# A change to a kernel

A Trainium2 kernel in Tile. Each change is traced through the code before it is run; then its result is given, and at the end why.

## The reference

~~~python
import numpy as np
import jax
import jax.numpy as jnp
def _softmax(x, axis=-1):
    return jax.nn.softmax(x, axis=axis)
def _gelu(x):
    return jax.nn.gelu(x, approximate=True)
def _silu(x):
    return jax.nn.silu(x)
def _sigmoid(x):
    return jax.nn.sigmoid(x)
def _layernorm(x, axis=-1, eps=1e-5):
    m = jnp.mean(x, axis=axis, keepdims=True)
    v = jnp.var(x, axis=axis, keepdims=True)
    return (x - m) / jnp.sqrt(v + eps)
def _scatter_add(tgt, idx, src, axis=0):
    return tgt.at[idx].add(src)
def _segment_sum(src, seg, n):
    return jax.ops.segment_sum(src, seg, n)
kernel_name = 'mk_gnn_preln_d1_gnn_64_194223'
def setup_inputs(seed: int = 0):
    np.random.seed(seed)
    _w = jnp.asarray
    def _rec_inputs():
        import jax
        import jax.numpy as jnp
        _gk = jax.random.key(seed)
        x = -0.000202 + 1 * jax.random.normal(jax.random.fold_in(_gk, 1), (100000, 64), jnp.float32)
        _s = jax.random.randint(jax.random.fold_in(_gk, 2), (1600000,), 0, 100000, jnp.int32)
        _d = jax.random.randint(jax.random.fold_in(_gk, 3), (1600000,), 0, 100000, jnp.int32)
        _loop = jnp.arange(100000, dtype=jnp.int32)
        src = jnp.concatenate([_s, _d, _loop])
        dst = jnp.concatenate([_d, _s, _loop])
        _o = jnp.argsort(dst, stable=True)
        src = src[_o]
        dst = dst[_o]
        return x, src, dst
    x, src, dst = _rec_inputs()
    def _L0_gnn_setup():
        import jax, jax.numpy as jnp
        import numpy as np
        V = 100000
        E = 1600000
        C_IN = 64
        C_OUT = 64
        key = jax.random.key(seed)
        k1, k2, k3, k4, k5 = jax.random.split(key, 5)
        features = jax.random.normal(k1, (V, C_IN), dtype=jnp.float32)
        src = jax.random.randint(k2, (E,), 0, V, dtype=jnp.int32)
        tgt = jnp.sort(jax.random.randint(k3, (E,), 0, V, dtype=jnp.int32))
        W = jax.random.normal(k4, (C_OUT, 2 * C_IN), dtype=jnp.float32) * (1.0 / np.sqrt(2 * C_IN))
        b = jax.random.normal(k5, (C_OUT,), dtype=jnp.float32) * 0.01
        return {'features': features, 'src': src, 'tgt': tgt, 'W': W, 'b': b}
    _L0_gnn_all = _L0_gnn_setup()
    _L0_gnn_in = {k: v for k, v in _L0_gnn_all.items() if k in ('W', 'b', )}
    del _L0_gnn_all
    return {
        "x": x,
        "src": src,
        "dst": dst,
        "L0_gnn_W": _L0_gnn_in["W"],
        "L0_gnn_b": _L0_gnn_in["b"],
    }
def reference(x, src, dst, L0_gnn_W, L0_gnn_b):
    import jax
    import jax.numpy as jnp
    def _L0_gnn_ref(features, src, tgt, W, b):
        import jax, jax.numpy as jnp
        import numpy as np
        V = 100000
        E = 1600000
        C_IN = 64
        C_OUT = 64
        num_v = features.shape[0]
        local = features[tgt]
        nbr = features[src]
        x = jnp.concatenate([local, nbr - local], axis=-1)
        y = jnp.einsum('ec,oc->eo', x, W) + b
        s = jax.ops.segment_sum(y, tgt, num_segments=num_v)
        cnt = jax.ops.segment_sum(jnp.ones((y.shape[0],), y.dtype), tgt, num_segments=num_v)
        cnt = cnt[:, None]
        return jnp.where(cnt > 0, s / jnp.maximum(cnt, 1.0), 0.0)
    h = jnp.maximum(_layernorm(x, axis=-1), 0.0)
    x = x + _L0_gnn_ref(h, src, dst, L0_gnn_W, L0_gnn_b)
    return x
~~~

## The kernel

This version passes the check below. Parts that the changes do not touch are left out, as marked.

~~~python
from contextlib import ExitStack, nullcontext
import numpy as np
import concourse.bacc as bacc
import concourse.bass as bass
import concourse.tile as tile
from concourse import mybir
from concourse._compat import with_exitstack
from concourse.bass import ds
from concourse.bass_utils import run_bass_kernel_spmd
from concourse.masks import make_identity
F32 = mybir.dt.float32
BF16 = mybir.dt.bfloat16
I32 = mybir.dt.int32
I16 = mybir.dt.int16
AF = mybir.ActivationFunctionType
ALU = mybir.AluOpType
AX = mybir.AxisListType
PSUM = bass.MemoryType.PSUM
DRAM = bass.MemoryType.DRAM
POOL = mybir.EngineType.Pool
SP = mybir.EngineType.SP
DVE = mybir.EngineType.DVE
P = 128
EPS = 1e-5
# ... lines 25 to 31 stand in the diff
LAG = 3
GATHER = 1230
STEP = 1300
GAP = 8
# ... lines 36 to 45 stand in the diff
SPILL = 128
PAD = 128
D = 4
NX = NT
BIAS = 0x30000000
END = 0x3A000000
H = 384
PIECE = 1536
COUNTS = 2
GAIN = 2.0 ** 40
PART = 1024
TG = 3
SUB = 8
def f32_of(bits):
    return float(np.array([bits], np.uint32).view(np.float32)[0])
def rows_of(v):
    return -(-(v + 2 * P) // (P * SUB)) * P * SUB
def nodes_per_step(npt):
    return max(t for t in range(4, 29, 4) if npt % t == 0)
def plan(v, e):
    wl = 1 << int(np.log2(82 * v / CH * 1.05))
    ew = wl - PAD
    turns = max(1, min((P // 2 - U0) // SB,
                       round((e - FIRST * CHUNK - 2 * U0 * ew) / (2 * SB * ew + KB * CHUNK))))
# ... lines 70 to 76 stand in the diff
    R, C = x.shape
    C1 = C + 1
    C3 = 3 * C
    CE = C3 + 1
    CT = C3 + 2
    NPT = R // P
    T = nodes_per_step(NPT)
    NW, EW = src_w.shape
    WL = EW + PAD
    SETS = NW // 2
    NCB = -(-V // CS)
    NHB = 2 * NCB
    CSH = CS // 2
    NS = NCB + NX
# ... lines 91 to 103 stand in the diff
    hb = dram.tile([R, C], F32, name="hb")
    h3 = dram.tile([RT, CT], BF16, name="h3")
    acc = dram.tile([R, C1], F32, name="acc")
    base_f = dram.tile([NMT, P], F32, name="base_f")
    base_i = dram.tile([NMT, P], I32, name="base_i")
    wb_d = dram.tile([NW, 1], I32, name="wb_d")
    ksort = dram.tile([NW * WL + NX * P, 1], I32, name="ksort")
    sr_d = dram.tile([SETS, NS, 2, P], I16, name="sr_d")
# ... lines 112 to 118 stand in the diff
    nc.gpsimd.iota(iota, pattern=[[1, P]], base=0, channel_multiplier=0,
                   allow_small_or_imprecise_dtypes=True)
    eps = consts.tile([P, 1], F32, name="eps")
    nc.vector.memset(eps, EPS)
    w_mean = consts.tile([P, 2, C], F32, name="w_mean")
    w_own = consts.tile([P, 2, C], F32, name="w_own")
    nc.vector.memset(w_mean, 0.0)
    nc.vector.memset(w_own, 0.0)
    for i in range(2):
        nc.sync.dma_start(w_own[i * C:i * C + C, i], wT[:C])
        nc.sync.dma_start(w_mean[i * C:i * C + C, i], wT[C:])
    nc.vector.tensor_sub(w_own, w_own, w_mean)
    base_b = consts.tile([P, NMT * P], F32, name="base_b")
    base_r = consts.tile([1, NMT * P], I32, name="base_r")
    pcol = consts.tile([P, 1], F32, name="pcol")
    nc.gpsimd.iota(pcol, pattern=[[0, 1]], base=0, channel_multiplier=1,
                   allow_small_or_imprecise_dtypes=True)
    wb_r = consts.tile([1, NW], I32, name="wb_r")
    turns = consts.tile([1, 2], I32, name="turns")
    ones = consts.tile([P, 1], F32, name="ones")
    nc.vector.memset(ones, 1.0)
    odd = consts.tile([P, 8], F32, name="odd")
    nc.vector.memset(odd, 0.0)
    x_v = x.rearrange("(p t) c -> p t c", p=P)
    hb_v = hb.rearrange("(p t) c -> p t c", p=P)
    h3_v = h3[:R].rearrange("(p t) c -> p t c", p=P)
# ... lines 145 to 162 stand in the diff
        xts = {}
        def load_x(t):
            if t < NPT:
                xts[t] = pre.tile([P, T, C], F32, name="xt", bufs=4)
                nc.sync.dma_start(xts[t], x_v[:, t:t + T])
        load_x(0)
        load_x(T)
        zeros = pre.tile([P, T, C1], F32, name="zeros", bufs=1)
        nc.gpsimd.memset(zeros, 0.0)
        for r in range(R, RT, P):
            n = min(P, RT - r)
            nc.scalar.dma_start(h3[r:r + n], zeros.rearrange("p t c -> p (t c)").bitcast(BF16)[:n, :CT])
        b_sb = pre.tile([P, C], F32, name="b_sb", bufs=1)
        nc.sync.dma_start(b_sb, b.to_broadcast([P, C]))
# ... lines 177 to 179 left out
        for i in range(3):
            nc.vector.tensor_copy(b_part, b_sb)
            nc.vector.tensor_sub(b_sb, b_sb, b_part)
            nc.vector.tensor_copy(b3[32 * i:32 * i + 1], b_part[32 * i:32 * i + 1, None, :].to_broadcast([1, 2, C]))
        ones3 = pre.tile([3 * 32, P], BF16, name="ones3", bufs=1)
        nc.vector.memset(ones3, 1.0)
        least = small.tile([P, NMT], F32, name="least", bufs=1)
        most = small.tile([P, NMT], F32, name="most", bufs=1)
        nc.vector.memset(least, 0.0)
        nc.vector.memset(most, 0.0)
        def bounds(m):
            n = min(P, NCH - m * P)
            d = pre.tile([P, CHUNK], I32, name="d")
            nc.sync.dma_start(d[:n], dst_p[m * P:m * P + n].rearrange("c p j -> c (p j)"))
            nc.vector.tensor_reduce(least[:n, m:m + 1], d[:n], axis=AX.X, op=ALU.min)
            if m == NMT - 1:
                nc.vector.scalar_tensor_tensor(d[:n], d[:n], float(V), d[:n], op0=ALU.is_lt, op1=ALU.mult)
            nc.vector.tensor_reduce(most[:n, m:m + 1], d[:n], axis=AX.X, op=ALU.max)
            if m < NMT - 1:
                return
            span = small.tile([P, NMT], F32, name="span", bufs=1)
            nc.vector.tensor_sub(span, most, least)
            nc.vector.tensor_reduce(odd[:, 0:1], span, axis=AX.X, op=ALU.max)
            nc.vector.tensor_scalar(odd[:, 0:1], odd[:, 0:1], float(P), None, op0=ALU.is_ge)
            l_ps = pre_ps.tile([NMT, P], F32, name="l_ps")
            nc.tensor.transpose(l_ps, least, ident)
            l_f = small.tile([NMT, P], F32, name="l_f", bufs=1)
# ... lines 207 to 213 left out
        for t in range(0, NPT, T):
            load_x(t + 2 * T)
            nc.sync.dma_start(acc_v[:, t:t + T], zeros)
            xt = xts.pop(t)
# ... lines 218 to 227 left out
            parts = pre.tile([P, T, CT], BF16, name="parts", bufs=3)
# ... lines 229 to 254 left out
    with tc.tile_pool(name="rows", bufs=5) as rows, \
            tc.tile_pool(name="index", bufs=2) as index, \
            tc.tile_pool(name="rows_ps", bufs=1, space=PSUM) as rows_ps:
        last = {}
        def number(at, engine, most):
            with tc.issue_after(last[engine].ins):
                return nc.values_load(at, engines=[engine], min_val=0, max_val=most)
        def behind():
            return tc.issue_after(last[DVE].ins) if DVE in last else nullcontext()
        later = []
        count = [0, 0]
        def add_later(due, add):
            later.append((count[0] + due, add))
        def add_now(all_of_them=False):
            while later and (all_of_them or (later[0][0] <= count[0] and count[0] - count[1] >= GAP)):
                later.pop(0)[1]()
                count[1] = count[0]
        def one_hot(out, numbers, n):
            shape = [out.shape[0], out.shape[1], n // D, D]
            nc.vector.tensor_tensor(out.rearrange("p k (a d) -> p k a d", d=D),
                                    numbers[:, :, None].to_broadcast(shape),
                                    upto[:shape[0], :n].rearrange("p (a d) -> p a d", d=D)[:, None].to_broadcast(shape),
                                    ALU.is_equal)
        def chunks(first, n, dynamic=None):
            def load(q):
                k = min(KG, n - q)
                at = slice(first + q, first + q + k) if dynamic is None else ds(dynamic + q, k)
                si = index.tile([P, KG, J], I32, name="si")
                nc.sync.dma_start(si[:, :k], src_p[at].rearrange("k p j -> p k j"))
                di = index.tile([P, KG, J], I32, name="di")
                nc.sync.dma_start(di[:, :k], dst_p[at].rearrange("k p j -> p k j"))
                rel = index.tile([P, KG, J], F32, name="rel", bufs=1)
                nc.vector.tensor_sub(rel[:, :k], di[:, :k], base_b[:, at][:, :, None].to_broadcast([P, k, J]))
# ... lines 288 to 294 stand in the diff
                if dynamic is None:
                    nc.gpsimd.indirect_dma_start(
                        out=acc, out_offset=bass.IndirectOffsetOnAxis(ap=rows_to, axis=0),
                        in_=sums, in_offset=None, compute_op=ALU.add)
                else:
                    at = number(base_r[0:1, ds(dynamic + q, 1)], POOL, V)
                    nc.gpsimd.dma_start(acc[ds(at, P)], sums, accum_op=ALU.add)
            ahead = load(0)
            before = None
            for q in range(n + 1):
                u = q % KG
                if q < n and u == 0:
                    si, near, to = ahead
                if q < n:
                    hot = rows.tile([P, J, P], BF16, name="hot", bufs=3)
                    nb = rows.tile([P, J, CT], BF16, name="nb")
                if before is not None:
                    ps = rows_ps.tile([P, CE], F32, name="ps")
                for j in range(J):
# ... lines 314 to 316 left out
                    if q < n:
                        last[POOL] = nc.gpsimd.indirect_dma_start(
                            out=nb[:, j], out_offset=None, in_=h3,
                            in_offset=bass.IndirectOffsetOnAxis(ap=si[:, u, j:j + 1], axis=0))
                        count[0] += 1
                    if before is not None:
                        nc.tensor.matmul(ps, lhsT=before[1][:, j], rhs=before[2][:, j, :CE], start=j == 0, stop=j == J - 1)
                    if q < n:
                        add_now()
                        yield
                if u == KG - 2 and q + 2 < n:
                    with behind():
                        ahead = load(q + 2)
                if before is not None:
                    sums = rows.tile([P, C1], F32, name="sums", bufs=LAG + 2)
                    with behind():
                        nc.vector.tensor_reduce(sums[:, :C], ps[:, :C3].rearrange("p (s c) -> p c s", s=3),
                                                axis=AX.X, op=ALU.add)
                        nc.vector.tensor_copy(sums[:, C:], ps[:, C3:])
                    add_later((LAG - 1) * J, lambda b=before[0], s=sums: addition(*b, s))
                if q < n:
                    before = ((q, to[:, u:u + 1]), hot, nb)
            add_now(True)
        def drain(events):
            for _ in events:
                pass
        def sort_windows(keys, piece, small, ps):
# ... lines 344 to 376 left out
            def merge(p, k):
# ... lines 378 to 395 left out
                parts = []
# ... lines 397 to 451 left out
            for t in range(len(tail) + 2 * regions):
                for i in range(regions):
                    q = t - 2 * i
                    if 0 <= q < len(tail):
                        if i < len(tail[q]):
# ... lines 457 to 459 left out
                            while due >= 1.0 and nth < NHB and around(nth + 1).stop <= ready:
                                count_next()
                                due -= 1.0
                            yield 2.083 * n + 290
                        if q == len(tail) - 1:
                            ready = min(span * (i + 1), WL)
                            a = span * i
                            if a < WL:
                                nc.sync.dma_start(
                                    ksort[:NW * WL].rearrange("(w l) o -> w (l o)", w=NW)[:, a:ready],
                                    keys[:, a:ready].bitcast(I32))
            assert ready == WL
            end = piece.tile([NX, P], F32, name="end", bufs=1)
            nc.vector.memset(end, f32_of(END))
            nc.sync.dma_start(ksort[NW * WL:].rearrange("(x s) o -> x (s o)", x=NX), end.bitcast(I32))
            lo = piece.tile([NW, NHB + 2], F32, name="lo", bufs=1)
            nc.gpsimd.iota(lo.rearrange("w (c q) -> w c q", q=2), pattern=[[step, NCB + 1], [step // 2, 2]], base=-H,
                           channel_multiplier=0, allow_small_or_imprecise_dtypes=True)
            nc.vector.tensor_scalar(lo, lo, 0.0, float(WL - L), op0=ALU.max, op1=ALU.min)
            here = NHB - (NHB - nth) // 2
            for c in range(here + 1, NHB + 1):
                if nth < here:
                    count_next()
                last[DVE] = nc.vector.tensor_scalar(junk[:, 1], keys[:, around(c)], f32_of(BIAS + (c * CSH << 10)), None, op0=ALU.is_lt,
                                        op1=ALU.add, accum_out=pos[:, c:c + 1])
                yield 1050
            while nth < here:
                count_next()
            nc.vector.tensor_scalar(pos[:, 1:nth + 1], pos[:, 1:nth + 1], 0.5, L / 2, op0=ALU.mult, op1=ALU.add)
            edge = piece.tile([NW, 4, NHB], F32, name="edge", bufs=1)
            mid = pos[:, 1:NHB + 1]
            nc.vector.tensor_scalar(edge[:, 0], mid, float(L), None, op0=ALU.is_ge)
            nc.vector.tensor_scalar(edge[:, 1], mid, 0.0, None, op0=ALU.is_le)
            nc.vector.tensor_scalar(edge[:, 2], lo[:, 1:NHB + 1], 0.0, None, op0=ALU.is_gt)
            nc.vector.tensor_mul(edge[:, 1], edge[:, 1], edge[:, 2])
            nc.vector.tensor_add(mid, mid, lo[:, 1:NHB + 1])
            size = piece.tile([NW, NHB + 1], F32, name="size", bufs=1)
            nc.vector.tensor_sub(size, pos[:, 1:], pos[:, :NHB + 1])
            nc.vector.tensor_scalar(odd[:NW, 2:3], size[:, NHB:], float(NX * P), None, op0=ALU.is_gt)
            nc.vector.tensor_reduce(odd[:NW, 3:5], edge[:, :2], axis=AX.X, op=ALU.max)
            par = small.tile([NW, 2], F32, name="par", bufs=1)
            par_i = piece.tile([NW, 1], I32, name="par_i", bufs=1)
            nc.vector.tensor_copy(par_i, pcol[:NW])
# ... lines 503 to 509 stand in the diff
            for q in range(2):
                nc.vector.scalar_tensor_tensor(at[:, :NCB, q], size[:, :NHB].rearrange("w (c q) -> w c q", q=2)[:, :, 0],
                                               par[:, q:q + 1], pos[:, :NHB].rearrange("w (c q) -> w c q", q=2)[:, :, q],
                                               op0=ALU.mult, op1=ALU.add)
                for i in range(NX):
                    nc.vector.tensor_scalar(at[:, NCB + i, q:q + 1], pos[:, NHB:NHB + 1], float(i * P + q * KS), None,
                                            op0=ALU.add)
# ... lines 517 to 552 stand in the diff
                kf = piece.tile([NW, SL, 2, KS], I32, name="kf", bufs=2)
                for c in range(m):
                    for q in range(2):
                        last[POOL] = nc.gpsimd.indirect_dma_start(
                            out=kf[:, c, q], out_offset=None, in_=ksort,
                            in_offset=bass.IndirectOffsetOnAxis(ap=at_i[:, c0 + c, q:q + 1], axis=0))
                kf = kf.rearrange("w c q s -> w (c q) s")[:, :2 * m]
                sr = piece.tile([NW, 2 * SL, KS], I32, name="sr", bufs=1)[:, :2 * m]
# ... lines 561 to 566 stand in the diff
                    mine = s16.rearrange("(g i) (c q) s -> i g c q s", i=2, q=2)[i]
                    if mb:
                        for q in range(2):
                            nc.sync.dma_start(sr_d[:, c0:c0 + mb, i ^ q, q * KS:q * KS + KS], mine[:, :mb, q])
# ... lines 571 to 577 stand in the diff
                for c in range(0, m, n4):
                    n = min(n4, m - c)
                    t_ps = g_ps.tile([P, 512], F32, name="gp")
                    t_ps = t_ps[:, :n * NW].rearrange("p (c w) -> p c w", c=n)
                    for i in range(n):
                        nc.tensor.transpose(t_ps[:, i], df[:, c + i], ident[:NW, :NW])
                    for i in range(n):
                        for half in range(NH):
                            nc.scalar.activation(
                                dt[:, :, c + i, :, half],
                                t_ps[:, i].rearrange("p (g i) -> p g i", i=2)[:, :, :, None].to_broadcast([P, SETS, 2, D]),
                                AF.Copy, bias=-float(half * HALF))
                if m == SL:
                    nc.sync.dma_start(dt_d[c0 // SL].rearrange("p g i -> p (g i)"), dt.rearrange("p g c i h d -> p (g c i h d)"))
# ... lines 592 to 623 stand in the diff
            tabs, srs, dts, owns, beyond, ghots, dhots, gs = {}, {}, {}, {}, {}, {}, {}, {}
            def fetch(t):
                u, s = divmod(t, NE)
                if u >= n:
                    return
# ... lines 629 to 650 stand in the diff
                    nc.sync.dma_start(xs, xs_d[:, at])
                    xt = load.tile([P, 2 * NH, D], I16, name="xt", bufs=2)
                    nc.sync.dma_start(xt.rearrange("p i d -> p (i d)"), xt_d[:, at].rearrange("s w i -> s (w i)"))
                    rows_x = load.tile([P, 2, CT], BF16, name="rows_x", bufs=2)
                    beyond[u] = xs, xt, rows_x
                if s == (NE - 2 if late and u == 0 else NE // 3):
                    xs, xt, rows_x = beyond[u]
                    for i in range(2):
                        last[POOL] = nc.gpsimd.indirect_dma_start(
                            out=rows_x[:, i], out_offset=None, in_=h3,
                            in_offset=bass.IndirectOffsetOnAxis(ap=xs[:, i:i + 1], axis=0))
            def one_hots(t):
                u, s = divmod(t, NE)
                if u < n:
                    m = min(2, NS - s)
# ... lines 666 to 678 stand in the diff
                    if m < 2:
                        one_hot(dh[:, 1].rearrange("p i (h n) -> p (i h) n", h=NH), beyond[u][1], HALF)
                    for i in range(2):
                        ghots[t + i], dhots[t + i] = gh[:, i], dh[:, i]
            def pick(t):
                u, s = divmod(t, NE)
                if u < n and s < NS:
                    gp = g_ps.tile([P, 512], F32, name="gp")
                    gp = gp[:, :2 * CE].rearrange("p (i c) -> p i c", i=2)
# ... lines 688 to 698 stand in the diff
                    else:
                        nc.scalar.copy(gs[t], gp)
            def put(t):
                u, s = divmod(t, NE)
                for i in range(2):
                    for b in range(NT):
                        o = 2 * i + b // 2
                        nc.tensor.matmul(total[:, o, b % 2 * CE:b % 2 * CE + CE],
                                         lhsT=dhots[t][:, i, b * P:b * P + P],
                                         rhs=gs[t][:, i] if s < NS else beyond[u][2][:, i, :CE],
                                         start=s == 0 and b % 2 == 0, stop=s == NE - 1, skip_group_check=True)
                if s < NE - 1:
                    return
                whole = load.tile([P, NT, 2 * CE], F32, name="whole", bufs=1)
                for o in range(NT):
                    nc.scalar.copy(whole[:, o], total[:, o, :2 * CE])
                whole = whole.rearrange("p o (k c) -> p (o k) c", k=2)
                for i in range(2):
                    sums = load.tile([P, NT, C1], F32, name="wsums", bufs=4)
                    for b in range(NT):
                        nc.vector.tensor_reduce(sums[:, b, :C], whole[:, NT * i + b, :C3].rearrange("p (s c) -> p c s", s=3),
                                                axis=AX.X, op=ALU.add)
                    nc.vector.tensor_copy(sums[:, :, C:], whole[:, NT * i:NT * i + NT, C3:])
                    def addition(w=(base + u) * 2 + i, sums=sums):
                        at = number(wb_r[0:1, ds(w, 1)], POOL, V - CH)
                        nc.gpsimd.dma_start(acc[ds(at, CH)].rearrange("(b p) c -> p b c", p=P), sums, accum_op=ALU.add)
# ... lines 725 to 729 left out
            for t in range(0, n * NE, 2):
# ... lines 731 to 736 left out
                put(t + 1)
                yield
        slots = []
        with tc.tile_pool(name="few", bufs=1) as few:
            ev = chunks(0, PA)
            owed = 0.0
            def gathers(ns):
                nonlocal owed
                owed += ns
                while owed > 0:
                    next(ev, None)
                    owed -= GATHER
# ... lines 749 to 758 stand in the diff
            with tc.tile_pool(name="w_ps", bufs=1, space=PSUM) as wps:
                w_ps = wps.tile([1, P], F32, name="w_ps")
                nc.tensor.transpose(w_ps, worst, ident)
                w_all = few.tile([1, 1], F32, name="w_all")
                nc.vector.tensor_reduce(w_all, w_ps, axis=AX.X, op=ALU.max)
                nc.vector.tensor_copy(turns[:, 0:1], w_all)
                nc.vector.tensor_scalar_mul(turns[:, 1:2], w_all, float(NF))
            with tc.tile_pool(name="load", bufs=3) as load, tc.tile_pool(name="hots", bufs=3) as hots, \
                    tc.tile_pool(name="g_ps", bufs=2, space=PSUM) as g_ps, \
                    tc.tile_pool(name="a_ps", bufs=1, space=PSUM) as a_ps:
# ... lines 769 to 775 stand in the diff
                    gathers(2 * STEP)
                drain(ev)
                add_now(True)
                with tc.For_i(0, (SETS - U0) // SB, 1) as g:
                    ev = chunks(None, KB, PA + g * KB)
                    next(ev)
                    owed = 0.0
                    for _ in pairs(U0 + g * SB, SB):
                        owed += 2 * (KB * J - 1) / (SB * NE)
                        while owed > 0:
                            next(ev, None)
                            owed -= 1
                    drain(ev)
# ... lines 789 to 791 left out
    with tc.tile_pool(name="clear", bufs=1) as one:
# ... lines 793 to 797 left out
    with tc.tile_pool(name="any", bufs=2) as edge, tc.tile_pool(name="any_c", bufs=1) as one, \
            tc.tile_pool(name="any_ps", bufs=4, space=PSUM) as edge_ps:
        aside = one.tile([P, 1], F32, name="aside")
        nc.vector.tensor_scalar_add(aside, pcol, float(ASIDE))
        before = one.tile([P, P], F32, name="before")
        nc.vector.tensor_scalar(before, iota, pcol, None, op0=ALU.is_lt)
        with tc.For_i(0, n_slow, 1) as c:
            si = edge.tile([P, JA], I32, name="si")
            nc.sync.dma_start(si, src_a[ds(c, 1)].rearrange("o p j -> p (o j)"))
            di = edge.tile([P, JA], I32, name="di")
            nc.sync.dma_start(di, dst_a[ds(c, 1)].rearrange("o p j -> p (o j)"))
            dr = edge.tile([P, P, JA], I32, name="dr")
            nc.scalar.dma_start(dr.rearrange("q p j -> q (p j)"),
                                dst_a[ds(c, 1)].rearrange("o p j -> o (p j)").to_broadcast([P, P * JA]))
            nb = edge.tile([P, JA, CT], BF16, name="nb")
            for j in range(JA):
                nc.gpsimd.indirect_dma_start(
                    out=nb[:, j], out_offset=None, in_=h3,
                    in_offset=bass.IndirectOffsetOnAxis(ap=si[:, j:j + 1], axis=0))
            same = edge.tile([P, JA, P], BF16, name="same")
# ... lines 818 to 821 left out
            first = edge.tile([P, JA], F32, name="first")
            nc.vector.tensor_reduce(first, prior, axis=AX.X, op=ALU.add)
            nc.vector.tensor_scalar(first, first, 0.0, None, op0=ALU.is_equal)
            to = edge.tile([P, JA], F32, name="to")
# ... lines 826 to 832 left out
                sums = edge.tile([P, C1], F32, name="sums", bufs=4)
# ... lines 834 to 838 left out
    with tc.tile_pool(name="post", bufs=2) as post, tc.tile_pool(name="post_ps", bufs=2, space=PSUM) as post_ps:
# ... lines 840 to 842 left out
                loads[t] = tuple(post.tile([P, T, w], F32, name=name, bufs=3) for name, w in (("at", C1), ("ht", C), ("xo", C)))
# ... lines 844 to 847 left out
        for t in range(0, NPT, T):
            load_all(t + 2 * T)
            at, ht, xo = loads.pop(t)
# ... lines 851 to 873 left out
def kernel(x, src, dst, L0_gnn_W, L0_gnn_b):
    x, src, dst = np.asarray(x), np.asarray(src), np.asarray(dst)
    V, C = x.shape
# ... lines 877 to 905 left out
~~~

## The check

Each version is built for the chip and then run in the instruction-level simulator with its race detector on. The run must end, and the outputs must be finite and agree with the reference within bounds. A version can fail by a data race, a semaphore race, a deadlock, NaN or inf, wrong values, a read of memory that it has not written, or a refusal by the build. The simulator fills memory that was never written with NaN and refuses most reads of bytes that still belong to an earlier tile. Tile gives a tile its slot at its first write; tiles of one tag take their slots in the order in which the code first writes them, while other ready work may be reordered; a deadlock over slots is found when the kernel is built.

## Change 1, to the kernel above

~~~diff
--- before.py
+++ after.py
@@ -25,7 +25,7 @@
 J = 28
 CHUNK = P * J
 SB = 19
-KB = 99
+KB = 102
 U0 = 3
 KG = 16
 JH = 14
@@ -36,10 +36,9 @@
 JA = 16
 CH = 512
 NT = CH // P
-KP = 109
-KQ = 112
-NB = 3
-CS = 2 * KP * NB
+CS = 640
+NB = CS // P
+KH = P // 2
 KS = P // 2
 HALF = 256
 NH = CH // HALF
@@ -70,7 +69,7 @@
     nw = 2 * (U0 + turns * SB)
     chunks = -(-(e - nw * ew) // CHUNK)
     return wl, nw, max(chunks, turns * KB)
-FIRST = 79
+FIRST = 71
 @with_exitstack
 def gnn_preln(ctx: ExitStack, tc, x, src_w, dst_w, src_p, dst_p, src_a, dst_a, wT, b, out, V, E):
     nc = tc.nc
@@ -91,13 +90,14 @@
     NE = NS + 1
     SL = 6
     AHEAD = 8
+    NTB = -(-NCB // TG)
     RT = max(R, NCB * CS)
     NCH = src_p.shape[0]
     PA = NCH - (SETS - U0) // SB * KB
     NMT = -(-NCH // P)
     NF = src_a.shape[0]
     ASIDE = V + P
-    assert NCB % TG == 0 and (NHB - 1) * CSH + KQ * NB <= RT
+    assert NT == 4 and NB == 5 and CSH == 2 * P + KH
     assert 2 * C == P and NS % 2 == 1 and NW <= P and PA >= 0
     consts = ctx.enter_context(tc.tile_pool(name="consts", bufs=1))
     dram = ctx.enter_context(tc.tile_pool(name="dram", bufs=1, space=DRAM))
@@ -112,7 +112,7 @@
     dt_d = dram.tile([-(-NS // SL), P, SETS, SL * 2 * NH * D], I16, name="dt_d")
     xs_d = dram.tile([SPILL, NW], I32, name="xs_d")
     xt_d = dram.tile([SPILL, NW, NH * D], I16, name="xt_d")
-    tables = dram.tile([NCB // TG, KQ, TG * 2, NB * CT], BF16, name="tables")
+    tables = dram.tile([NTB, P, TG, NB * CT], BF16, name="tables")
     ident = consts.tile([P, P], F32, name="ident")
     make_identity(nc, ident)
     iota = consts.tile([P, P], F32, name="iota")
@@ -145,18 +145,16 @@
     acc_v = acc.rearrange("(p t) c -> p t c", p=P)
     out_v = out.rearrange("(p t) c -> p t c", p=P)
     cps = ctx.enter_context(tc.tile_pool(name="cps", bufs=1, space=PSUM))
-    c32 = cps.tile([P, (NB * P + HALF) // 2], I32, name="c32")
+    c32 = cps.tile([P, (NT * P + HALF) // 2], I32, name="c32")
     with tc.tile_pool(name="c16s", bufs=1) as c16s:
-        c16_s = c16s.tile([P, NB * P + HALF], I16, name="c16_s")
-        nc.gpsimd.iota(c16_s[:, :NB * P].rearrange("p (b s) -> p b s", b=NB), pattern=[[1, NB], [0, P]], base=0,
-                       channel_multiplier=NB)
-        nc.gpsimd.iota(c16_s[:, NB * P:], pattern=[[1, HALF]], base=0, channel_multiplier=0)
+        c16_s = c16s.tile([P, NT * P + HALF], I16, name="c16_s")
+        nc.gpsimd.iota(c16_s[:, :NT * P].rearrange("p (b s) -> p b s", b=NT), pattern=[[P, NT], [0, P]], base=0,
+                       channel_multiplier=1)
+        nc.gpsimd.iota(c16_s[:, NT * P:], pattern=[[1, HALF]], base=0, channel_multiplier=0)
         nc.vector.tensor_scalar(c32, c16_s.bitcast(I32), 0, None, op0=ALU.bitwise_or)
     c16 = c32.bitcast(I16)
-    who = c16[:, :NB * P].rearrange("p (b s) -> p b s", b=NB)
-    upto = c16[:, NB * P:]
-    who_own = consts.tile([P, NT, P], I16, name="who_own")
-    nc.gpsimd.iota(who_own, pattern=[[1, NT], [0, P]], base=0, channel_multiplier=NT)
+    who = c16[:, :NT * P].rearrange("p (b s) -> p b s", b=NT)
+    upto = c16[:, NT * P:]
     with tc.tile_pool(name="pre", bufs=2) as pre, tc.tile_pool(name="small", bufs=4) as small, \
             tc.tile_pool(name="pre_ps", bufs=1, space=PSUM) as pre_ps, \
             tc.tile_pool(name="st_ps", bufs=2, space=PSUM) as st_ps:
@@ -288,7 +286,7 @@
                 near = index.tile([P, KG, J, D], I16, name="near")
                 nc.vector.tensor_scalar(near[:, :k], rel[:, :k, :, None].to_broadcast([P, k, J, D]), float(2 * CH), None,
                                         op0=ALU.min)
-                to = index.tile([P, KG], I32, name="to")
+                to = index.tile([P, KG], I32, name="to", bufs=3)
                 nc.vector.tensor_scalar(to[:, :k], base_b[:, at], pcol, None, op0=ALU.add)
                 return si, near, to
             def addition(q, rows_to, sums):
@@ -503,7 +501,7 @@
             nc.vector.tensor_scalar(par_i, par_i, 1, None, op0=ALU.bitwise_and)
             nc.vector.tensor_copy(par[:, 0:1], par_i)
             nc.vector.tensor_scalar(par[:, 1:2], par[:, 0:1], -1.0, None, op0=ALU.mult)
-            row = piece.tile([NW, 1], F32, name="row", bufs=1)
+            row = small.tile([NW, 1], F32, name="row", bufs=1)
             nc.gpsimd.iota(row, pattern=[[0, 1]], base=0, channel_multiplier=WL,
                            allow_small_or_imprecise_dtypes=True)
             at = piece.tile([NW, NS, 2], F32, name="at", bufs=1)
@@ -517,36 +515,71 @@
             at_i = small.tile([NW, NS, 2], I32, name="at_i", bufs=1)
             nc.vector.tensor_scalar(at_i, at, row, None, op0=ALU.add)
             first = small.tile([NW, NS, 2], I32, name="first", bufs=1)
-            nc.gpsimd.iota(first, pattern=[[CS, NS], [CSH, 2]], base=BIAS >> 10, channel_multiplier=0)
+            nc.gpsimd.iota(first, pattern=[[CS, NS], [CSH - KH, 2]], base=BIAS >> 10, channel_multiplier=0)
             turned = piece.tile([NW, 2], F32, name="turned", bufs=1)
-            nc.vector.tensor_scalar(turned, par, float(CSH), None, op0=ALU.mult)
+            nc.vector.tensor_scalar(turned, par, float(CSH - KH), None, op0=ALU.mult)
             for q in range(2):
                 nc.vector.tensor_scalar(first[:, :NCB, q], first[:, :NCB, q], turned[:, q:q + 1], None, op0=ALU.add)
             nc.vector.memset(first[:, NCB:], (BIAS >> 10) + NCB * CS)
-            fit = edge[:, 2]
+            limit = small.tile([NW, 2], F32, name="limit", bufs=1)
+            nc.vector.tensor_scalar(limit[:, 0:1], par[:, 0:1], float(KH), float(CSH), op0=ALU.mult, op1=ALU.add)
+            nc.vector.tensor_scalar(limit[:, 1:2], par[:, 0:1], float(-KH), float(CSH + KH), op0=ALU.mult, op1=ALU.add)
+            fit = small.tile([NW, NHB], F32, name="fit", bufs=1)
             nc.vector.tensor_scalar_min(fit, size[:, :NHB], float(KS))
-            over = piece.tile([NW, 2, NHB], F32, name="over", bufs=1)
-            nc.vector.tensor_sub(over[:, 0], size[:, :NHB], fit)
-            nc.vector.tensor_tensor_scan(over[:, 1], ones[:NW].to_broadcast([NW, NHB]), over[:, 0], 0.0,
-                                         op0=ALU.mult, op1=ALU.add)
-            nc.vector.tensor_scalar(odd[:NW, 5:6], over[:, 1, NHB - 1:], float(SPILL), None, op0=ALU.is_gt)
-            beyond = small.tile([NW, 2, SPILL], F32, name="beyond", bufs=1)
+            more = piece.tile([NW, NHB], F32, name="more", bufs=1)
+            nc.vector.tensor_sub(more, size[:, :NHB], fit)
+            over = small.tile([NW, NHB], F32, name="over", bufs=1)
+            nc.vector.tensor_tensor_scan(over, ones[:NW].to_broadcast([NW, NHB]), more, 0.0, op0=ALU.mult, op1=ALU.add)
+            nc.vector.tensor_scalar(odd[:NW, 5:6], over[:, NHB - 1:], float(SPILL), None, op0=ALU.is_gt)
+            slots[:] = at_i, first, row, fit, over, limit
+            last.pop(DVE)
+        def find_beyond(piece):
+            row, fit, over = slots[2:5]
+            beyond = piece.tile([NW, 2, SPILL], F32, name="beyond", bufs=1)
             xpos, xno = beyond[:, 0], beyond[:, 1]
+            upto_s = piece.tile([NW, NHB], F32, name="upto_s", bufs=1)
             for s in range(SPILL):
-                nc.vector.scalar_tensor_tensor(edge[:, 3], over[:, 1], float(s), fit, op0=ALU.is_le, op1=ALU.mult,
+                nc.vector.scalar_tensor_tensor(upto_s, over, float(s), fit, op0=ALU.is_le, op1=ALU.mult,
                                                accum_out=xpos[:, s:s + 1])
-                if s % 8 == 7:
-                    yield 8 * 450
-            nc.vector.tensor_scalar(xno, iota[:NW, :SPILL], over[:, 1, NHB - 1:], None, op0=ALU.is_ge)
+                if s % 16 == 15:
+                    yield
+            nc.vector.tensor_scalar(xno, iota[:NW, :SPILL], over[:, NHB - 1:], None, op0=ALU.is_ge)
             nc.vector.tensor_add(xpos, xpos, iota[:NW, :SPILL])
             nc.vector.tensor_scalar(xpos, xpos, row, float(KS), op0=ALU.add, op1=ALU.add)
             xin = piece.tile([NW, SPILL], F32, name="xin", bufs=1)
             nc.vector.tensor_scalar(xin, xno, -1.0, 1.0, op0=ALU.mult, op1=ALU.add)
             nc.vector.tensor_mul(xpos, xpos, xin)
-            slots[:] = at_i, first, beyond
-            last.pop(DVE)
+            b_ps = g_ps.tile([P, 512], F32, name="gp")
+            b_ps = b_ps[:, :2 * NW].rearrange("p (i w) -> p i w", i=2)
+            for i in range(2):
+                nc.tensor.transpose(b_ps[:, i], beyond[:, i], ident[:NW, :NW])
+            xat = piece.tile([P, NW], I32, name="xat", bufs=1)
+            nc.vector.tensor_copy(xat, b_ps[:, 0])
+            xno = piece.tile([P, NW], F32, name="xno", bufs=1)
+            nc.vector.tensor_copy(xno, b_ps[:, 1])
+            yield
+            kx = piece.tile([P, NW], I32, name="kx", bufs=1)
+            for w in range(NW):
+                last[POOL] = nc.gpsimd.indirect_dma_start(
+                    out=kx[:, w:w + 1], out_offset=None, in_=ksort,
+                    in_offset=bass.IndirectOffsetOnAxis(ap=xat[:, w:w + 1], axis=0))
+                if w % 8 == 7:
+                    yield
+            xs = piece.tile([P, NW], I32, name="xs", bufs=1)
+            nc.vector.tensor_scalar(xs, kx, 10, None, op0=ALU.logical_shift_right)
+            nc.vector.tensor_scalar(xs, xs, float(-(BIAS >> 10)), float(V), op0=ALU.add, op1=ALU.min)
+            nc.sync.dma_start(xs_d, xs)
+            nc.vector.tensor_scalar(kx, kx, 1, CH - 1, op0=ALU.logical_shift_right, op1=ALU.bitwise_and)
+            rx = piece.tile([P, NW], F32, name="rx", bufs=1)
+            nc.vector.scalar_tensor_tensor(rx, xno, float(2 * CH), kx, op0=ALU.mult, op1=ALU.add)
+            xt = piece.tile([P, NW, NH, D], I16, name="xt", bufs=1)
+            for half in range(NH):
+                nc.vector.tensor_scalar(xt[:, :, half], rx[:, :, None].to_broadcast([P, NW, D]), float(-half * HALF), None,
+                                        op0=ALU.add)
+            nc.sync.dma_start(xt_d.rearrange("s w i -> s (w i)"), xt.rearrange("s w h d -> s (w h d)"))
         def fill_slots(piece):
-            at_i, first, beyond = slots
+            at_i, first, limit = *slots[:2], slots[5]
+            rest = find_beyond(piece)
             for c0 in range(0, NS, SL):
                 m = min(SL, NS - c0)
                 mb = min(max(NCB - c0, 0), m)
@@ -561,6 +594,13 @@
                 nc.vector.tensor_scalar(sr, kf, 10, None, op0=ALU.logical_shift_right)
                 nc.vector.tensor_tensor(sr, sr, first[:, c0:c0 + m].rearrange("w c q -> w (c q)")[:, :, None]
                                         .to_broadcast([NW, 2 * m, KS]), ALU.subtract)
+                df = piece.tile([NW, SL, P], F32, name="df", bufs=1)
+                past = df.bitcast(I32).rearrange("w c (q s) -> w (c q) s", q=2)[:, :2 * mb]
+                if mb:
+                    for q in range(2):
+                        of = [a.rearrange("w (c q) s -> w c q s", q=2)[:, :, q] for a in (past, sr[:, :2 * mb])]
+                        nc.vector.tensor_scalar(*of, limit[:, q:q + 1], float(2 * CS), op0=ALU.is_ge, op1=ALU.mult)
+                    nc.vector.tensor_tensor(sr[:, :2 * mb], sr[:, :2 * mb], past, ALU.add)
                 s16 = piece.tile([NW, 2 * SL, KS], I16, name="s16", bufs=2)
                 nc.vector.tensor_scalar(s16[:, :2 * m], sr, float(2 * CS), -1.0, op0=ALU.min, op1=ALU.max)
                 for i in range(2):
@@ -571,7 +611,6 @@
                     if mb < m:
                         nc.sync.dma_start(sr_d[:, c0 + mb:c0 + m, i], mine[:, mb:m].rearrange("g c q s -> g c (q s)"))
                 nc.vector.tensor_scalar(kf, kf, 1, CH - 1, op0=ALU.logical_shift_right, op1=ALU.bitwise_and)
-                df = piece.tile([NW, SL, P], F32, name="df", bufs=1)
                 nc.scalar.copy(df.rearrange("w c s -> w (c s)")[:, :m * P], kf.rearrange("w c s -> w (c s)"))
                 dt = piece.tile([P, SETS, SL, 2, NH, D], I16, name="dt", bufs=1)
                 n4 = 512 // NW
@@ -592,32 +631,9 @@
                 else:
                     nc.sync.dma_start(dt_d[c0 // SL][:, :, :m * 2 * NH * D],
                                       dt[:, :, :m].rearrange("p g c i h d -> p g (c i h d)"))
+                next(rest, None)
                 yield
-            b_ps = g_ps.tile([P, 512], F32, name="gp")
-            b_ps = b_ps[:, :2 * NW].rearrange("p (i w) -> p i w", i=2)
-            for i in range(2):
-                nc.tensor.transpose(b_ps[:, i], beyond[:, i], ident[:NW, :NW])
-            xat = piece.tile([P, NW], I32, name="xat", bufs=1)
-            nc.vector.tensor_copy(xat, b_ps[:, 0])
-            xno = piece.tile([P, NW], F32, name="xno", bufs=1)
-            nc.vector.tensor_copy(xno, b_ps[:, 1])
-            kx = piece.tile([P, NW], I32, name="kx", bufs=1)
-            for w in range(NW):
-                last[POOL] = nc.gpsimd.indirect_dma_start(
-                    out=kx[:, w:w + 1], out_offset=None, in_=ksort,
-                    in_offset=bass.IndirectOffsetOnAxis(ap=xat[:, w:w + 1], axis=0))
-            xs = piece.tile([P, NW], I32, name="xs", bufs=1)
-            nc.vector.tensor_scalar(xs, kx, 10, None, op0=ALU.logical_shift_right)
-            nc.vector.tensor_scalar(xs, xs, float(-(BIAS >> 10)), float(V), op0=ALU.add, op1=ALU.min)
-            nc.sync.dma_start(xs_d, xs)
-            nc.vector.tensor_scalar(kx, kx, 1, CH - 1, op0=ALU.logical_shift_right, op1=ALU.bitwise_and)
-            rx = piece.tile([P, NW], F32, name="rx", bufs=1)
-            nc.vector.scalar_tensor_tensor(rx, xno, float(2 * CH), kx, op0=ALU.mult, op1=ALU.add)
-            xt = piece.tile([P, NW, NH, D], I16, name="xt", bufs=1)
-            for half in range(NH):
-                nc.vector.tensor_scalar(xt[:, :, half], rx[:, :, None].to_broadcast([P, NW, D]), float(-half * HALF), None,
-                                        op0=ALU.add)
-            nc.sync.dma_start(xt_d.rearrange("s w i -> s (w i)"), xt.rearrange("s w h d -> s (w h d)"))
+            drain(rest)
             yield
         def pairs(base, n, late=None):
             total = a_ps.tile([P, NT, 512], F32, name="total")
@@ -629,22 +645,22 @@
                 if s < NS and s % SL == 0:
                     m = min(SL, NS - s)
                     srs[u, s // SL] = sr = load.tile([P, SL, 2, P], I16, name="srs", bufs=4)
-                    k = P if s + m > NCB else KQ
                     last[SP] = nc.sync.dma_start(
-                        sr[:k, :m].rearrange("p c i s -> p (c i s)"),
-                        sr_d[ds(base + u, 1), s:s + m].rearrange("o c i s -> o (c i s)").to_broadcast([k, m * 2 * P]))
+                        sr[:, :m].rearrange("p c i s -> p (c i s)"),
+                        sr_d[ds(base + u, 1), s:s + m].rearrange("o c i s -> o (c i s)").to_broadcast([P, m * 2 * P]))
                     dts[u, s // SL] = dt = load.tile([P, SL, 2 * NH, D], I16, name="dt", bufs=4)
                     nc.sync.dma_start(dt[:, :m].rearrange("p c i d -> p (c i d)"),
                                       dt_d[s // SL][:, ds(base + u, 1), :m * 2 * NH * D].rearrange("p o i -> p (o i)"))
                 if s < NCB and s % TG == 0:
-                    tabs[u, s // TG] = tab = load.tile([KQ, TG, 2, NB, CT], BF16, name="tab")
-                    nc.sync.dma_start(tab.rearrange("p c h b f -> p (c h b f)"), tables[s // TG].rearrange("p c x -> p (c x)"))
+                    m = min(TG, NCB - s)
+                    tabs[u, s // TG] = tab = load.tile([P, TG, NB, CT], BF16, name="tab")
+                    nc.sync.dma_start(tab[:, :m].rearrange("p c b f -> p (c b f)"),
+                                      tables[s // TG][:, :m].rearrange("p c x -> p (c x)"))
                 if s == 2 * SL:
                     owns[u] = load.tile([P, 2, NT, CT], BF16, name="own", bufs=1)
                     for i in range(2):
                         at = number(wb_r[0:1, ds((base + u) * 2 + i, 1)], SP, V - CH)
-                        nc.sync.dma_start(owns[u][:, i].rearrange("p b f -> p (b f)"),
-                                          h3[ds(at, CH)].rearrange("(p b) f -> p (b f)", p=P))
+                        nc.sync.dma_start(owns[u][:, i], h3[ds(at, CH)].rearrange("(b p) f -> p b f", p=P))
                 if s == (late if late and u == 0 else NE // 4):
                     at = ds((base + u) * 2, 2)
                     xs = load.tile([P, 2], I32, name="xs", bufs=2)
@@ -666,13 +682,13 @@
                     mb = min(max(NCB - s, 0), m)
                     c = s % SL
                     gh = hots.tile([P, 2, 2, NT, P], BF16, name="gh")
-                    for a, z, to, of, k in ((0, mb, NB, who, KP), (mb, m, NT, who_own, P)):
+                    for a, z, to in ((0, mb, NT - 1), (mb, m, NT)):
                         if a < z:
-                            shape = [k, 2 * (z - a), to, P]
+                            shape = [P, 2 * (z - a), to, P]
                             nc.vector.tensor_tensor(
-                                gh[:k, a:z, :, :to].rearrange("p c i b s -> p (c i) b s"),
-                                srs[u, s // SL][:k, c + a:c + z].rearrange("p c i s -> p (c i) s")[:, :, None, :].to_broadcast(shape),
-                                of[:k, None].to_broadcast(shape), ALU.is_equal)
+                                gh[:, a:z, :, :to].rearrange("p c i b s -> p (c i) b s"),
+                                srs[u, s // SL][:, c + a:c + z].rearrange("p c i s -> p (c i) s")[:, :, None, :].to_broadcast(shape),
+                                who[:, None, :to].to_broadcast(shape), ALU.is_equal)
                     dh = hots.tile([P, 2, 2, CH], BF16, name="dh")
                     one_hot(dh[:, :m].rearrange("p c i (h n) -> p (c i h) n", h=NH),
                             dts[u, s // SL][:, c:c + m].rearrange("p c i d -> p (c i) d"), HALF)
@@ -688,11 +704,14 @@
                     gs[t] = hots.tile([P, 2, CE], BF16, name="gs")
                     block = s < NCB
                     for i in range(2):
-                        row = tabs[u, s // TG][:KP, s % TG, i] if block else owns[u][:, i]
-                        k, n_ = (KP, NB) if block else (P, NT)
-                        for b in range(n_):
-                            nc.tensor.matmul(gp[:, i], lhsT=ghots[t][:k, i, b], rhs=row[:, b, :CE],
-                                             start=b == 0, stop=b == n_ - 1)
+                        if not block:
+                            parts = [(b, owns[u][:, i, b]) for b in range(NT)]
+                        else:
+                            row = tabs[u, s // TG][:, s % TG]
+                            parts = [(b, row[:, b + 2 * i]) for b in range(NT - 1)]
+                        for b, of in parts:
+                            nc.tensor.matmul(gp[:, i], lhsT=ghots[t][:, i, b], rhs=of[:, :CE],
+                                             start=b == 0, stop=b == len(parts) - 1)
                     if block:
                         nc.scalar.copy(gs[t][:KS], gp[:KS])
                         nc.scalar.copy(gs[t][KS:], gp[KS:, ::-1])
@@ -749,10 +768,10 @@
             with tc.tile_pool(name="keys", bufs=1) as big, tc.tile_pool(name="piece", bufs=2) as piece, \
                     tc.tile_pool(name="sort_ps", bufs=2, space=PSUM) as ps:
                 for i, ns in enumerate(sort_windows(big.tile([NW, WL], F32, name="keys"), piece, few, ps)):
-                    for k in range((i - 40) * 4 // 5, (i - 39) * 4 // 5):
-                        if 0 <= k < NHB:
-                            nc.sync.dma_start(tables[k // (2 * TG), :, k % (2 * TG)],
-                                              h3[k * CSH:k * CSH + KQ * NB].rearrange("(p b) f -> p (b f)", b=NB))
+                    k, r = divmod(i - 40, 2)
+                    if 0 <= k < NCB and r == 0:
+                        nc.sync.dma_start(tables[k // TG, :, k % TG].rearrange("p (b f) -> p b f", b=NB),
+                                          h3[k * CS:(k + 1) * CS].rearrange("(b p) f -> p b f", b=NB))
                     gathers(ns)
             worst = few.tile([P, 1], F32, name="worst")
             nc.vector.tensor_reduce(worst, odd, axis=AX.X, op=ALU.max)
@@ -769,7 +788,6 @@
                 with tc.tile_pool(name="slots", bufs=2) as piece:
                     steps = pairs(0, U0, NE - AHEAD // 2)
                     for i, _ in enumerate(fill_slots(piece)):
-                        gathers(3 * GATHER if i > 2 else GATHER)
                         for _ in range(SL // 2 if 2 < i < -(-NS // SL) else 0):
                             next(steps)
                 for _ in steps:
~~~

### Trace

1. Hunks in order.
- Constants: `KB` 99→102, `FIRST` 79→71, `CS` 654→640, `NB = CS // P`, new `KH = 64`; `KP`, `KQ` go.
- `NTB`, a new assert, and `tables` as `[NTB, P, TG, NB * CT]`.
- `c32`/`c16`: `who` becomes `[P, NT, P]`; `who_own` is removed.
- Tag `to` gets `bufs=3`.
- `row`, `fit`, `over`, `limit` move to or are new in `small`; `first` steps by `CSH - KH`.
- The spill search moves to the generator `find_beyond`, pool `slots`; its PSUM tile uses tag `gp`.
- `fill_slots`: `df` is allocated earlier and lent as `past`.
- `pairs`: `srs`, `tab`, `own` loads; `gh` one-hots; matmul operands in `pick`.
- The table copy schedule changes; a `gathers` call in the fill loop goes.

2. Sizes. R = 98·1024 = 100352. NCB = ceil(100000/640) = 157, NHB = 314, CSH = 320, NS = 161, NE = 162, NTB = 53. In `plan`, wl = 16384 and ew = 16256; turns = round(2948000/983296) = 3, so NW = 120 and SETS = 60. Chunks = ceil(1349280/3584) = 377, and PA = 377 − 306 = 71. The asserts hold: NB = 5, 320 = 256 + 64, NS odd, PA ≥ 0.

3. RT = max(100352, 157·640 = 100480) = 100480. Does anything write h3 rows 100352..100479? The loop `for r in range(R, RT, P)` was empty before (153·654 < R) and now runs once, with n = 128. It copies `zeros...bitcast(BF16)[:n, :CT]`, 194 columns of 3640, after the `memset`. The rows are written; block 156 reads up to row 100480 exactly.

4. Tables. `k, r = divmod(i - 40, 2)` needs i = 40 + 312 = 352 for k = 156. The old schedule needed about i = 422 for k = 305, and it passed, so the old generator yielded that often. The removed yields number 128/8 = 16, leaving above 400. All 157 blocks get written. In group 52 only member 0 is written; the load takes `m = min(TG, NCB - s)` = 1 at s = 156 and `pick` reads `s % TG` = 0. No unwritten read.

5. Does `who` agree with the row layout? The iota gives b·128 + p. Table row `(b p)` puts node b·128 + p at partition p, block b, and `owns` uses the same `"(b p) f -> p b f"`. For a block, i = 0 uses table blocks 0..2 and i = 1 uses `b + 2 * i` = 2..4, so half 1 is relative to row 256 = CSH − KH. `first` steps by 256 for q = 1, and `turned` adds ±256 for odd windows, where q = 0 holds half 1. Half 1's own nodes come out as 64..383.

6. The old code dropped a key of the next half since 327 values ended the one-hot. Now `who` covers 384 values, so half 0 could pick a node 320..383 twice. `limit` answers this: even windows 320 for q = 0 and 384 for q = 1; odd windows 384 and 320. `past` = (sr ≥ limit)·1280 is added to sr, and the clamp yields 1280, which matches nothing. Below 64 in half 1 nothing arises in a sorted window, because slots start at that half's position; the next window's small keys are far negative and clamp to −1. Counted once.

7. `past` aliases `df`. The order in code is: `tensor_scalar` writes past, `tensor_tensor` reads it into sr, then `nc.scalar.copy` writes df. All are accesses of one tile, so the write-after-read is tracked; the preceding iteration's transposes of the old `df` come earlier in code than the first write, so the slot is freed. Shapes: df as int32 `[120, 12, 64]`, cut to 2·mb; at c0 = 156 m = 5 and mb = 1, giving two rows. Integer values stay below 2^24, where the Trainium skill says the vector ALU's fp32 computation is exact.

8. `one_hots` at s = 156 has m = 2, mb = 1: the loop writes `gh[:, 0:1, :, :3]` and `gh[:, 1:2, :, :4]`. `pick` reads blocks 0..2 for t = 156 and 0..3 for t = 157. Block 3 of a table member is never read. The comparison has one PSUM input (`who`) and one SBUF input (`srs`), all 128 partitions loaded now. The Trainium skill's PSUM page permits one PSUM tensor input and int16 reads at element alignment.

9. PSUM: `c32` is 384·4 = 1536 B, one bank. With `ps` 1, `gp` 2 and `total` 4, the count is 8 banks. In `gp`, i = 0 finishes its three matmuls before i = 1's `start` clears bits, so its data stay.

10. `find_beyond`: `slots[2:5]` are row, fit, over and `slots[5]` is limit, matching the assignment. The tiles live in `few`, which outlives the sort pools. All 128 columns of `xpos` are written by `accum_out`, `xno` by one instruction, before the transposes into `gp`. That tile is written and drained to SBUF before the next yield, so no rotation holds it across other `gp` users.

11. Does the spill data arrive before `pairs` reads it? Yields: 8 + 1 + 120/8 = 24, so the 25th `next(rest)` writes `xs_d` and `xt_d`; there are 27 fill iterations, then `drain(rest)`. `pairs(0, U0, NE - 4)` reads `xs_d` at s = 158. Steps run for i = 3..26, three each, 72 steps or t up to 143; with a fetch lead of 8 that is about 151 during filling. By iteration 25 the writes stand in the code. The reads follow them, and the tracked DRAM tiles order them.

12. Slot data likewise: NS/6 gives 27 blocks as before (157/6 also 27), so block i is stored before steps reach it at the same margin.

13. Chunks: 102 = 6·16 + 6, so the last `load(96)` takes k = 6, issued at u = 14, q = 94, since 96 < 102. With 71, `load(64)` takes 7. `to` with three slots only relaxes reuse. The removed `gathers` leaves work to the `gathers(2 * STEP)` calls and, if any is left, to `drain(ev)`, which still precede `add_now(True)` and the loop.

14. Space: `tab` falls 6984→5820 B on three buffers (−3492), `who_own` −1024; `few` gains about 2500 less the 1024 of `beyond`; `slots` gains about 2280. The net is slightly negative. The sort phase loses `over` and gains `more` in `piece`; near level.

15. The lines that encode own-window keys are left out; `first[:, NCB:]` still uses NCB·CS and no printed line ties them to the removed names. The riskiest new access is half 0 with `who` overlapping half 1's rows, closed by `limit` and the `past` addition. Nothing printed fails, so the forecast is a pass.

Verdict before the run: it passes the check (chance of passing: 82 in 100).

### Result

The version passed the check. It also gave the right result on a Trainium2 chip.

## Why change 1 passed

A near version failed with a data race:

~~~text
PsumBankConflict: PSUM bank conflict (core 0): PE WRITE(gp_13323) and the earlier PE WRITE(gp_13323) both use PSUM bank 2, partitions 0-31, and nothing orders them: the earlier instruction is PE instruction #4904 and engine PE is only synchronized with PE instructions through #4898. PSUM collision: two Tensor Engine matmuls from different row tiles (stationary operands at SBUF partitions 0 and 64, tiling mode 64x128) write the same PSUM bank quadrant (partitions 0-127 and 0-127) without ordering. The PE array runs different row tiles of one tiling mode concurrently; on trn2 this is NRT error 1004 (PSUM_COLLISION) at 4 or more fp32 columns per matmul and silently wrong sums at 1-2 columns.
[cut]
~~~

From that version to this one (the hunks that bear on the fault; one other is left out):

~~~diff
--- before.py
+++ after.py
@@ -522,4 +522,7 @@
                 nc.vector.tensor_scalar(first[:, :NCB, q], first[:, :NCB, q], turned[:, q:q + 1], None, op0=ALU.add)
             nc.vector.memset(first[:, NCB:], (BIAS >> 10) + NCB * CS)
+            limit = small.tile([NW, 2], F32, name="limit", bufs=1)
+            nc.vector.tensor_scalar(limit[:, 0:1], par[:, 0:1], float(KH), float(CSH), op0=ALU.mult, op1=ALU.add)
+            nc.vector.tensor_scalar(limit[:, 1:2], par[:, 0:1], float(-KH), float(CSH + KH), op0=ALU.mult, op1=ALU.add)
             fit = small.tile([NW, NHB], F32, name="fit", bufs=1)
             nc.vector.tensor_scalar_min(fit, size[:, :NHB], float(KS))
@@ -529,8 +532,8 @@
             nc.vector.tensor_tensor_scan(over, ones[:NW].to_broadcast([NW, NHB]), more, 0.0, op0=ALU.mult, op1=ALU.add)
             nc.vector.tensor_scalar(odd[:NW, 5:6], over[:, NHB - 1:], float(SPILL), None, op0=ALU.is_gt)
-            slots[:] = at_i, first, row, fit, over
+            slots[:] = at_i, first, row, fit, over, limit
             last.pop(DVE)
         def find_beyond(piece):
-            _, _, row, fit, over = slots
+            row, fit, over = slots[2:5]
             beyond = piece.tile([NW, 2, SPILL], F32, name="beyond", bufs=1)
             xpos, xno = beyond[:, 0], beyond[:, 1]
@@ -576,5 +579,5 @@
             nc.sync.dma_start(xt_d.rearrange("s w i -> s (w i)"), xt.rearrange("s w h d -> s (w h d)"))
         def fill_slots(piece):
-            at_i, first = slots[:2]
+            at_i, first, limit = *slots[:2], slots[5]
             rest = find_beyond(piece)
             for c0 in range(0, NS, SL):
@@ -592,4 +595,11 @@
                 nc.vector.tensor_tensor(sr, sr, first[:, c0:c0 + m].rearrange("w c q -> w (c q)")[:, :, None]
                                         .to_broadcast([NW, 2 * m, KS]), ALU.subtract)
+                df = piece.tile([NW, SL, P], F32, name="df", bufs=1)
+                past = df.bitcast(I32).rearrange("w c (q s) -> w (c q) s", q=2)[:, :2 * mb]
+                if mb:
+                    for q in range(2):
+                        of = [a.rearrange("w (c q) s -> w c q s", q=2)[:, :, q] for a in (past, sr[:, :2 * mb])]
+                        nc.vector.tensor_scalar(*of, limit[:, q:q + 1], float(2 * CS), op0=ALU.is_ge, op1=ALU.mult)
+                    nc.vector.tensor_tensor(sr[:, :2 * mb], sr[:, :2 * mb], past, ALU.add)
                 s16 = piece.tile([NW, 2 * SL, KS], I16, name="s16", bufs=2)
                 nc.vector.tensor_scalar(s16[:, :2 * m], sr, float(2 * CS), -1.0, op0=ALU.min, op1=ALU.max)
@@ -697,14 +706,11 @@
                     for i in range(2):
                         if not block:
-                            parts = [(slice(0, P), b, owns[u][:, i, b]) for b in range(NT)]
+                            parts = [(b, owns[u][:, i, b]) for b in range(NT)]
                         else:
                             row = tabs[u, s // TG][:, s % TG]
-                            if i == 0:
-                                parts = [(slice(0, P), b, row[:, b]) for b in range(2)] + [(slice(0, KH), 2, row[:, 2])]
-                            else:
-                                parts = [(slice(KH, P), 0, row[:, 2])] + [(slice(0, P), b, row[:, b + 2]) for b in (1, 2)]
-                        for j, (k, b, of) in enumerate(parts):
-                            nc.tensor.matmul(gp[:, i], lhsT=ghots[t][k, i, b], rhs=of[k, :CE],
-                                             start=j == 0, stop=j == len(parts) - 1)
+                            parts = [(b, row[:, b + 2 * i]) for b in range(NT - 1)]
+                        for b, of in parts:
+                            nc.tensor.matmul(gp[:, i], lhsT=ghots[t][:, i, b], rhs=of[:, :CE],
+                                             start=b == 0, stop=b == len(parts) - 1)
                     if block:
                         nc.scalar.copy(gs[t][:KS], gp[:KS])
~~~

The change lets the two halves of a 640-row table block share block 2: half 0 uses blocks 0 to 2 and half 1 uses 2 to 4. Half 0 owns only the first 64 rows of block 2 (320 = 256 + 64).

The near version enforced that by partition slices: `(slice(0, KH), 2, row[:, 2])` last for `i == 0`, then `(slice(KH, P), 0, row[:, 2])` first for `i == 1`. Both matmuls write the same `gp` tile. The message names stationary operands at partitions 0 and 64, mode 64x128, both on `gp_13323` in bank 2. The pair is these two adjacent matmuls: no other printed matmul writes `gp` from a slice of 64 partitions. The rule is in the message and in the Trainium skill's PSUM page: TensorE writes from different row tiles of one tiling mode into one bank and quadrant are not ordered by the queue.

In this version `parts = [(b, row[:, b + 2 * i]) for b in range(NT - 1)]` uses all 128 partitions, so no row tiles arise. Exclusion moves into the data: `limit` and `past` push rows at or past a half's end beyond every `who` value before the one-hot; rows below half 1 do not arise, since its slots start at its own position in the sorted window.

The trace in hindsight. The forecast was right. Steps 5, 6 and 8 carry it: 384 values per half, limits 320 or 384, and blocks 0 to 2 only.

Step 9 checks `start` in `gp` but not the row tiles. Its order is safe because each `lhsT=ghots[t][:, i, b]` spans all partitions, a fact it leaves unsaid.

Step 14 is false at "`slots` gains about 2280": `xin` (512 B) also moves into that pool, making 2792. By the printed tiles the net stays slightly negative.

Step 15's doubt over own-window keys rested on left-out lines, and step 11's lead of 8 also on unprinted fetch calls. The result shows that neither broke the kernel, though not what the exact lead is, and the chip run gave right values.

To carry over. When a matmul's operands are sliced to part of the partitions, check whether a neighbouring matmul from another row tile writes the same PSUM bank. If the slices are replaced by masking, recount which index values the mask must push out of range.
